# A change to a kernel

A Trainium2 kernel in raw Bass. Each change is traced through the code before it is run; then its result is given, and at the end why.

## The inputs

From the reference program:

~~~python
kernel_name = 'mk_gnn_ffn_d1_gnn_r8_e10ea5'
~~~

The reference program's inputs, by name, type and shape:

~~~text
x: float32 [3750, 256]
src: int32 [120000]
dst: int32 [120000]
edge_type_8: int32 [120000]
L0_gnn_conv_weights: float32 [8, 4, 256, 64]
L0_gnn_attn_l: float32 [8, 4, 64]
L0_gnn_attn_r: float32 [8, 4, 64]
L0_gnn_h_bias: float32 [256]
L0_ffn_Wr: float32 [256, 8]
L0_ffn_br: float32 [8]
L0_ffn_ln_g: float32 [8, 256]
L0_ffn_ln_b: float32 [8, 256]
L0_ffn_W1: float32 [8, 256, 1024]
L0_ffn_b1: float32 [8, 1024]
L0_ffn_W2: float32 [8, 1024, 256]
L0_ffn_b2: float32 [8, 256]
~~~

## The kernel

This version passes the check below. Parts that the changes do not touch are left out, as marked.

~~~python
from contextlib import ExitStack
import numpy as np
import concourse.bass as bass
import concourse.mybir as mybir
F32 = mybir.dt.float32
I32 = mybir.dt.int32
U32 = mybir.dt.uint32
ALU = mybir.AluOpType
ACT = mybir.ActivationFunctionType
AX = mybir.AxisListType
P = 128
N_NODES = 3750
N_EDGES = 120000
D = 256
HEADS = 4
# ... lines 16 to 18 left out
HID = 1024
TILES = -(-N_NODES // P)
ROWS = TILES * P
KD = D // P
# ... lines 23 to 41 stand in the diff
GBUFS = 3
AHEAD = 3
LBP = 67
LBJ = EBLOCKS // LBP
assert LBP * LBJ == EBLOCKS
SLOT_TILE = 256
NODE_BUF = (GROUPS - 3) % GBUFS
assert NODE_BUF == 2
BATCHES_R = ((0, 6), (6, 16), (16, TILES))
# ... lines 51 to 58 left out
assert HALVES_OF[FIRST3:].count(2) == N_BIG and HALVES_OF[FIRST3:].count(1) == N_SMALL
assert 2 * P * BATCHES_R[0][1] - EXPERTS * (P - 1) > (EARLY1 - 1) * P
assert 2 * P * BATCHES_R[1][1] - EARLY1 * P - EXPERTS * (2 * P - 1) > (EARLY2 - 1) * 2 * P
# ... lines 62 to 66 left out
IN_LAST = N_NODES - (TILES - 1) * P
# ... lines 68 to 74 left out
C_ID, C_IOTA, C_MASKU, C_SELH, C_IOTA8, C_MASKB, C_THR, C_NUMBER, C_TILE, C_SELHT, C_TRI, C_HEAD, C_SLOT = (
# ... lines 76 to 79 left out
def constants():
    c = np.zeros((P, C_W), np.float32)
    p = np.arange(P)
    c[:, C_ID:C_ID + P] = np.eye(P)
    c[:, C_IOTA:C_IOTA + P] = p[None, :]
    c[:, C_MASKU:C_MASKU + GU] = p[:, None] // HEADS == np.arange(GU)[None, :]
    c[:, C_SELH:C_SELH + HEADS] = p[:, None] % HEADS == np.arange(HEADS)[None, :]
    c[:, C_IOTA8:C_IOTA8 + RELS] = np.arange(RELS)[None, :]
    c[:, C_MASKB:C_MASKB + GB] = p[:, None] // (HEADS * BLK) == np.arange(GB)[None, :]
    c[:, C_NUMBER] = p
    c[:, C_THR:C_THR + TILES - 1] = P * (np.arange(TILES - 1)[None, :] + 1)
    c[:, C_TILE:C_TILE + TILES - 1] = np.arange(TILES - 1)[None, :]
    c[:HEADS, C_SELHT:C_SELHT + P] = p[None, :] % HEADS == np.arange(HEADS)[:, None]
    c[:, C_TRI:C_TRI + P] = p[:, None] < p[None, :]
    for k in range(KD):
        c[:, C_HEAD + k * HEADS:C_HEAD + (k + 1) * HEADS] = (k * P + p[:, None]) // HD == np.arange(HEADS)[None, :]
    c[:, C_SLOT:C_SLOT + N_SLOT] = np.arange(N_SLOT)[None, :]
    c[:, C_NODE] = p < IN_LAST
    for k in range(2):
        c[:, C_AWAY + k] = np.where(p < IN_LAST, 0, NO_ROW + k * P + p)
    return c
# ... lines 101 to 108 stand in the diff
    def start(self, base):
        self.base, self.n = base, 0
    def __call__(self, ins):
        ins.then_inc(self.sem, 1)
        self.n += 1
        self.eng.wait_ge(self.sem, self.base + self.n)
def wait_apart(pool, sem, value, carrier):
    pool.wait_ge(sem, value)
    pool.sem_inc(carrier, 1)
def mean_var(dve, step, stats, mean, var):
    even, odd = stats[:, :, 1], stats[:, :, 4]
    dve.tensor_tensor(mean, even, odd, ALU.subtract)
# ... lines 121 to 125 left out
def load_records(nc, sp, sb, edges, meta, g, landed, of=range(GB)):
    edge_rows = edges.rearrange("t h c e -> (t h) (c e)")
    for b in of:
        if b % 4 == 0:
            starts = nc.values_load_multi_w_load_instructions(
                sb["pair_row"][0:1, bass.ds(g, 1), b:b + 4].rearrange("a g b -> a (g b)"), engines=(mybir.EngineType.SP,),
                min_val=0, max_val=(CHUNK_ROWS - BLK) * HEADS)[1]
        at = starts[b % 4]
        sp.dma_start(meta[b * BLK * HEADS:(b + 1) * BLK * HEADS], edge_rows[bass.ds(at, BLK * HEADS), :]).then_inc(landed, 16)
def records_to_rows(dve, sb, meta, rows, g, ready, value):
    dst, src, typ = (meta[:, k * UNIT:(k + 1) * UNIT] for k in range(3))
    dve.scalar_tensor_tensor(rows[:, 0], src, float(RELS), typ, ALU.mult, ALU.add)
    dve.tensor_copy(rows[:, 2], typ)
    dve.tensor_scalar(rows[:, 1], dst, sb["tile_off"][:, bass.ds(g, 1)], None, ALU.add).then_inc(ready, 1)
    dve.wait_ge(ready, value)
def record_marks(dve, sb, rows, g, r):
    cat, reset = sb["cat"], sb["reset"]
    dve.tensor_scalar(cat[:, r, 2:4], rows[:, 1, 0:UNIT:UNIT - 1], 64.0, sb["tile_of"][:, bass.ds(g, 1)], ALU.mult, ALU.add)
# ... lines 144 to 148 left out
def type_column(dve, sb, ps, r):
    iota8 = sb["cst"][:, C_IOTA8:C_IOTA8 + RELS]
    return dve.tensor_tensor(sb["typeT"][:, r], ps[:, 2 * P:3 * P:HEADS].unsqueeze(2).to_broadcast([P, GU, RELS]),
                             iota8.unsqueeze(1).to_broadcast([P, GU, RELS]), ALU.is_equal)
# ... lines 153 to 155 left out
def node_stage(nc, sb, x, conv, conv_t, attn, attn_rows, edges, numbers_dram, feats, slots_x, cst_dram, bias, xb_dram):
    with ExitStack() as ctx:
        def t(name, shape, dt=F32):
            return ctx.enter_context(nc.sbuf_tensor(name, shape, dt))
        def sem(name):
            return ctx.enter_context(nc.semaphore(name))
# ... lines 162 to 164 left out
        BATCHES = ((0, LEAD + 1), (LEAD + 1, 14), (14, TILES))
        JOBS = [(i, pair) for pair in range(4) for i in range(LEAD)] + [(i, pair) for i in range(LEAD, TILES) for pair in range(4)]
        LAST_JOB = [max(n for n, job in enumerate(JOBS) if job[0] == i) for i in range(TILES)]
        xs = t("x_rows", [P, TILES, D])
        xb = t("x_biased", [P, TILES, D])
# ... lines 170 to 176 left out
        stats = t("stats", [P, TILES, 6])
        mean = t("mean", [P, TILES])
        std = t("std", [P, TILES])
        rstd = t("rstd", [P, TILES])
# ... lines 181 to 185 left out
        steps = TILES - 1
        last_i = t("last_i", [LBP, LBJ, 1], I32)
        last_f = t("last_f", [LBP, LBJ])
        below = t("below", [LBP, LBJ, steps])
# ... lines 190 to 205 stand in the diff
        x_in = [sem(f"x_in{b}") for b in range(len(BATCHES))]
        v_step = sem("v_step")
        var_ready, std_ready = sem("var_ready"), sem("std_ready")
        attn_ready, fold_ready, w_ready = sem("attn_ready"), sem("fold_ready"), sem("w_ready")
# ... lines 210 to 212 left out
        xh_ready, xT_ready, xT_copied = sem("xh_ready"), sem("xT_ready"), sem("xT_copied")
        pair_ready = sem("pair_ready")
        copied_act, copied_dve = sem("copied_act"), sem("copied_dve")
        row_stored = [sem(f"row_stored{q}") for q in range(LEAD)]
# ... lines 217 to 222 stand in the diff
        feats_tiles = feats.rearrange("(n r) w -> n (r w)", r=RELS)
        x_tiles = x.rearrange("(t p) f -> p t f", p=P)
        last_of = edges[0:EBLOCKS * BLK].rearrange("(p j k) h c e -> p j k h c e", j=LBJ, k=BLK)[:, :, BLK - 1, 0, 0, UNIT - 1:UNIT]
        PLAN0 = 8
        COLUMNS = [PLAN0 + 7 + 4 * g for g in range(AHEAD)]
        def on_act(n):
            return n < 16 or n % 2 == 0
        def act_done(n):
            return sum(on_act(m) for m in range(n + 1))
# ... lines 232 to 245 left out
        with nc.Block() as block:
            @block.sync
            def _(sp):
                sp.dma_start(attn_c[:], attn.rearrange("(k p) a -> p k a", p=P)).then_inc(attn_in, 16)
                sp.dma_start(cst[:], cst_dram).then_inc(cst_in, 16)
                lo, hi = BATCHES[0]
                sp.dma_start(xs[:, lo:hi], x_tiles[:, lo:hi]).then_inc(x_in[0], 16)
                for pair in range(4):
                    of = slice(2 * pair, 2 * pair + 2)
# ... lines 255 to 257 left out
                    else:
                        sp.dma_start(attn_all[:, pair - 1].rearrange("p r s c -> p (r s c)"),
                                     attn_rows[pair - 1:pair, :].to_broadcast([P, 4 * D])).then_inc(rows_in[pair - 1], 16)
# ... lines 261 to 263 left out
                for b, (lo, hi) in enumerate(BATCHES[1:], 1):
# ... lines 265 to 267 left out
                sp.dma_start(bias_all[:], bias.to_broadcast([P, D])).then_inc(bias_in, 16)
                sp.dma_start(numbers[:], numbers_dram).then_inc(last_in, 16)
                for i in range(TILES):
                    if i == TILES - 1:
# ... lines 272 to 279 left out
                    lo = RELS - 2 if i == TILES - 1 else 0
# ... lines 281 to 287 left out
                        lo, hi = BATCHES[b]
                        sp.wait_ge(xb_ready, b + 1)
                        sp.dma_start(xb_dram.rearrange("(t p) f -> p t f", p=P)[:, lo:hi], xb[:, lo:hi]).then_inc(xb_stored, 16)
# ... lines 291 to 297 stand in the diff
                sp.wait_ge(part_stored, 16)
                for q in range(LEAD):
                    sp.wait_ge(row_stored[q], 16 * (TILES // LEAD))
# ... lines 301 to 303 left out
            def _(pool):
                pool.memset(acc[:], 0.0).then_inc(acc_zero, 1)
                pool.wait_ge(bias_in, 16)
                for b, (lo, hi) in enumerate(BATCHES):
# ... lines 308 to 313 left out
            def _(dve):
                step = Chain(dve, v_step)
                def norms(b):
# ... lines 317 to 322 left out
                    dve.sem_inc(var_ready, 1)
# ... lines 324 to 327 left out
                def normalise(i):
                    if i >= 2:
                        dve.wait_ge(xT_ready, i - 1)
                    dve.tensor_scalar(xh[:, i % 2], xs[:, i], mean[:, i:i + 1], rstd[:, i:i + 1],
                                      ALU.subtract, ALU.mult).then_inc(xh_ready, 1)
                def count_blocks():
                    dve.wait_ge(last_in, 32)
                    step(dve.tensor_copy(last_f[:], last_i[:].rearrange("p j o -> p (j o)")))
                    step(dve.tensor_tensor(below[:], last_f[:].unsqueeze(2).to_broadcast([LBP, LBJ, steps]),
                                           cst[0:LBP, C_THR:C_THR + steps].unsqueeze(1).to_broadcast([LBP, LBJ, steps]),
                                           ALU.is_lt))
                    dve.tensor_reduce(belows[:], below[:].rearrange("p j d -> p d j"), AX.X, ALU.add).then_inc(counts_ready, 1)
# ... lines 340 to 357 stand in the diff
                        dve.wait_ge(rowsT_ready, g)
                    records_to_rows(dve, sb, meta[:, g % 2], rows, g, rows_ready, g + 1)
                    step(record_marks(dve, sb, rows, g, g))
                    scale_marks(dve, sb, g)
                def columns_of(g):
                    dve.wait_ge(rowsT_ready, g + 1)
                    type_column(dve, sb, psW, g)
                    index_columns(dve, sb, psW, g)
                def first_logit_columns():
                    dve.wait_ge(fold_ready, 1)
                    for k in range(KD):
                        ins = dve.tensor_copy(wext[:, k, 0:2, D:W], psW[:, k * 16:k * 16 + 16].rearrange("p (r c) -> p r c", r=2))
                    ins.then_inc(w_ready, 1)
                def logit_columns(pair):
                    of = slice(2 * pair, 2 * pair + 2)
# ... lines 373 to 376 left out
                    for k in range(KD):
                        step(dve.tensor_tensor(product[:], wext[:, k, of, 0:D].unsqueeze(2).to_broadcast([P, 2, 2, D]),
                                               attn_all[:, pair - 1], ALU.mult))
                        ins = dve.tensor_reduce(wext[:, k, of, D:W].rearrange("p r (s h) -> p r s h", s=2),
                                                product[:].rearrange("p r s (h c) -> p r s h c", h=HEADS), AX.X, ALU.add)
# ... lines 382 to 384 left out
                dve.memset(ones[:], 1.0)
# ... lines 386 to 389 left out
                dve.tensor_scalar(pad_row[:, D:D + 1], cst[:, C_NUMBER:C_NUMBER + 1], float(ROWS), None, ALU.add).then_inc(pad_ready, 1)
                for k in range(KD):
                    ins = dve.tensor_tensor(attn_d[:, k], attn_c[:, k, 0:4].unsqueeze(2).to_broadcast([P, 4, HEADS]),
                                            cst[:, C_HEAD + k * HEADS:C_HEAD + (k + 1) * HEADS].unsqueeze(1).to_broadcast(
# ... lines 394 to 408 left out
                for i in range(LEAD, TILES):
# ... lines 410 to 412 left out
                    if i + 2 < TILES:
                        normalise(i + 2)
                    evacuate(dve, dve.tensor_copy, lambda n: not on_act(n), copied_dve, range(4 * i, 4 * i + 4))
                    if i == PLAN0 - 3:
                        count_blocks()
# ... lines 418 to 424 stand in the diff
                        columns_of(COLUMNS.index(i - 1))
            @block.scalar
            def _(act):
# ... lines 428 to 444 left out
                for i in range(LEAD, TILES):
# ... lines 446 to 451 left out
            def _(pe):
# ... lines 453 to 459 left out
                def fold():
                    pe.wait_ge(wt_in, 16 * KD)
                    for k in range(KD):
                        for r in range(2):
                            at = k * 16 + r * 2 * HEADS
                            for c in range(KD):
                                ins = pe.matmul(psW[:, at:at + 2 * HEADS], wt[:, c, r, k * P:(k + 1) * P],
# ... lines 467 to 497 left out
                for i in range(LEAD, TILES):
                    pe.wait_ge(xT_copied, i + 1)
                    for pair in range(4):
                        features(4 * i + pair)
                        if pair == 0 and i - 1 in COLUMNS:
                            g = COLUMNS.index(i - 1)
                            pe.wait_ge(rows_ready, g + 1)
                            for k in range(3):
                                ins = pe.transpose(psW[:, k * P:(k + 1) * P], rows[:, k], ident)
                            ins.then_inc(rowsT_ready, 1)
                        if pair == 1 and i + 1 < TILES:
                            turn(i + 1)
                    if i == PLAN0 - 2:
                        pe.wait_ge(counts_ready, 1)
# ... lines 512 to 518 stand in the diff
            return ctx.enter_context(nc.sbuf_tensor(name, shape, dt))
        def psum(name, shape):
            return ctx.enter_context(nc.psum_tensor(name, shape, F32))
        def sem(name):
            return ctx.enter_context(nc.semaphore(name))
        cst, acc, er_sb, pair_tile, pair_row = sb["cst"], sb["acc"], sb["er"], sb["pair_tile"], sb["pair_row"]
        ident = cst[:, C_ID:C_ID + P]
        iota = cst[:, C_IOTA:C_IOTA + P]
        masku = cst[:, C_MASKU:C_MASKU + GU]
        selh = cst[:, C_SELH:C_SELH + HEADS]
        selht = cst[0:HEADS, C_SELHT:C_SELHT + P]
        meta = t("meta", [P, 3 * UNIT], I32)
# ... lines 531 to 533 left out
        hot = t("hot", [P, GBUFS, GU, P])
        hotT = t("hotT", [P, 2, QUAD * P])
# ... lines 536 to 556 left out
        SLOTS_Q = GU // QUAD
        LAG = 3
        PQ = QUAD // BLK
        meta_in = sem("meta_in")
        gath_in = [sem(f"gath_in{r}") for r in range(GBUFS)]
# ... lines 562 to 565 left out
        exp_ready, scaled, sum_ready, sum_used = sem("exp_ready"), sem("scaled"), sem("sum_ready"), sem("sum_used")
        scaled_act = sem("scaled_act")
# ... lines 568 to 570 left out
        def quads(g):
            if not isinstance(g, int):
                return SLOTS_Q
            return SIZES[g] // PQ if 0 <= g < GROUPS else 0
        def pairs_before(g):
            return BASES[g] if isinstance(g, int) else g * GB - SHORT
        def quads_before(g):
            return BASES[g] // PQ if isinstance(g, int) else g * SLOTS_Q - SHORT // PQ
        def bank(g, b, r):
            return ((BASES[g] if isinstance(g, int) else GB * r - SHORT) + b) % BANKS
        def landed(g, r, n):
            if isinstance(g, int):
                return 16 * BLK * sum(SIZES[r:g + 1:GBUFS])
            return 16 * BLK * GB * (n + 1) - (16 * BLK * SHORT if r == 0 else 0)
        def freed(g, j):
            if isinstance(g, int):
                return BASES[g - GBUFS] + min(PQ * j + PQ, SIZES[g - GBUFS])
            return pairs_before(g - GBUFS) + PQ * j + PQ
        def tiles_of(engine, g, j, n):
            numbers = pair_tile[0:1, bass.ds(g, 1), PQ * j:PQ * (j + n)].rearrange("a g b -> a (g b)")
            return nc.values_load_multi_w_load_instructions(
                numbers, engines=(engine,), min_val=0, max_val=TILES - 1,
                skip_runtime_bounds_check_because="a pair's tile is a count of TILES - 1 comparisons")[1]
        def each_period(eng, body, first, last_loop):
            for g in range(first):
                body(g, g % GBUFS, g // GBUFS)
            loops = (last_loop + 1 - first) // GBUFS
            with eng.Fori(0, loops) as i:
                for k in range(first, first + GBUFS):
                    body(i * GBUFS + k, k % GBUFS, i + k // GBUFS)
            for g in range(first + GBUFS * loops, GROUPS + 1):
                body(g, g % GBUFS, g // GBUFS)
        def there(g):
            return not isinstance(g, int) or 0 <= g < GROUPS
# ... lines 605 to 617 stand in the diff
                load_records(nc, sp, sb, edges, meta, AHEAD, meta_in)
                def period(g, r, n):
                    if there(g + AHEAD + 1):
                        sp.wait_ge(rows_ready, g + 1)
                        load_records(nc, sp, sb, edges, meta, g + AHEAD + 1, meta_in)
                each_period(sp, period, 2, GROUPS - AHEAD - 2)
                sp.dma_start(sb["wr_sb"][:], wr.rearrange("(k p) e -> p k e", p=P)).then_inc(sb["small_in"], 16)
                sp.dma_start(sb["br_all"][:], br.to_broadcast([P, EXPERTS])).then_inc(sb["small_in"], 16)
                sp.wait_ge(sum_ready, BASES[LAST2])
                sp.wait_ge(gath_in[LAST % GBUFS], landed(LAST, LAST % GBUFS, 0))
                x_tiles = xb.rearrange("(t p) f -> p t f", p=P)
                for b, (lo, hi) in enumerate(BATCHES_R):
                    sp.dma_start(rows_of_nodes(sb)[:, lo:hi], x_tiles[:, lo:hi]).then_inc(sb["x_in"][b], 16)
            @block.gpsimd
            def _(pool):
                def gather_features(g, r, n):
                    if not there(g):
                        return
                    if not isinstance(g, int) or g >= AHEAD:
                        wait_apart(pool, idx_ready, g - (AHEAD - 1), carrier)
                    for j in range(quads(g)):
                        if not isinstance(g, int) or g >= GBUFS:
                            wait_apart(pool, sum_ready, freed(g, j), carrier)
# ... lines 641 to 647 stand in the diff
                def meta_rows(g, r):
                    dve.wait_ge(meta_in, 16 * GB * (g - (AHEAD - 1)))
                    records_to_rows(dve, sb, meta, rows, g, rows_ready, g - (AHEAD - 1))
                    step(record_marks(dve, sb, rows, g, r))
# ... lines 652 to 656 left out
                def pick_right(g, r, b):
                    half = GU // 2
                    units = half if not isinstance(g, int) or g else SIZES[0] * BLK
                    us = slice(b * half, b * half + units)
                    dve.wait_ge(er_done, quads_before(g) + min(quads(g), (b + 1) * SLOTS_Q // 2))
                    all4 = er_all[:, 0:units * RELS * HEADS].rearrange("p (u h r) -> p u h r", u=units, r=RELS)
                    step(dve.tensor_tensor(all4, psE[:, 0:units * RELS * HEADS].rearrange("p (u h r) -> p u h r", r=RELS, h=HEADS),
                                           typeT[:, r, us].unsqueeze(2).to_broadcast([P, units, HEADS, RELS]), ALU.mult))
                    dve.tensor_reduce(er_e[:, us], all4, AX.X, ALU.add).then_inc(picked, 1)
# ... lines 666 to 673 left out
                def chunk_maxima(g, r):
# ... lines 675 to 679 left out
                    dve.tensor_tensor(spread[:], cat[:, r].unsqueeze(2).to_broadcast([P, 5, GU]),
                                      masku.unsqueeze(1).to_broadcast([P, 5, GU]), ALU.mult).then_inc(spread_ready, 1)
                def chain_maxima(g):
# ... lines 683 to 685 left out
                    used = SIZES[g] * BLK if isinstance(g, int) else GU
# ... lines 687 to 691 left out
                    step(dve.tensor_scalar(no_go[:, 0:GU], go_on[:, 0:GU], 1.0, BIG, ALU.subtract, ALU.mult))
                    step(dve.tensor_scalar(single[:, 0:GU], single[:, 0:GU], 1.0, BIG, ALU.subtract, ALU.mult))
# ... lines 694 to 703 left out
                    step(dve.tensor_tensor(phi_log[:], r_last[:, 0:1], yz[:, 0, 0:1], ALU.subtract))
# ... lines 705 to 708 left out
                def shifts(g, r):
# ... lines 710 to 716 left out
                    dve.tensor_tensor(dn[:], psS[:, S_ET:S_ET + UNIT], seg[:, 1], ALU.subtract).then_inc(dn_ready, 1)
# ... lines 718 to 722 left out
                def scale(g, r, j):
                    if j >= quads(g) or by_act(g, j):
                        return
                    feat = gath[:, r, j * QUAD:(j + 1) * QUAD, 0:D].rearrange("p u (h d) -> p u h d", h=HEADS)
                    alpha = psA[:, r * P + j * QUAD * HEADS:r * P + (j + 1) * QUAD * HEADS].rearrange("p (u h) -> p u h", h=HEADS)
                    dve.tensor_tensor(feat, feat, alpha.unsqueeze(3).to_broadcast([P, QUAD, HEADS, HD]),
                                      ALU.mult).then_inc(scaled, 1)
                def add(g, j, r, into):
                    if j >= quads(g):
                        return
                    for b in range(PQ * j, PQ * j + PQ):
                        dve.wait_ge(sum_ready, pairs_before(g) + b + 1)
                        dve.tensor_tensor(into[b % PQ], into[b % PQ], psP[:, bank(g, b, r), 0:FW], ALU.add).then_inc(sum_used, 1)
                        dve.wait_ge(sum_used, pairs_before(g) + b + 1)
                def carry_over(g, into):
                    dve.tensor_tensor(into[:, D:FW], into[:, D:FW], phi[:], ALU.mult)
                    feat = into[:, 0:D].rearrange("p (h d) -> p h d", h=HEADS)
                    step(dve.tensor_tensor(feat, feat, phi[:].unsqueeze(2).to_broadcast([P, HEADS, HD]), ALU.mult))
# ... lines 741 to 743 left out
                used = SIZES[0] * BLK
                assert used <= GU // 2
# ... lines 746 to 748 left out
                dve.sem_inc(picked, 1)
# ... lines 750 to 752 left out
                def last_period(g, r, ra):
# ... lines 754 to 756 left out
                    sums4, sums5 = load_tiles(a, 4)
                    add(a, 3, ra, sums3)
                    chain_maxima(g)
                    add(a, 4, ra, sums4)
                    sums6, sums7 = load_tiles(a, 6)
                    shifts(g, r)
                    add(a, 5, ra, sums5)
                    add(a, 6, ra, sums6)
                    sums0, sums1 = load_tiles(g, 0)
                    dve.wait_ge(exp_ready, g + 1)
                    scale(g, r, 0)
                    scale(g, r, 1)
                    add(a, 7, ra, sums7)
                    carry_over(g, sums0[0])
                    add(g, 0, r, sums0)
                    scale(g, r, 3)
                    add(g, 1, r, sums1)
                    scale(g, r, 5)
                    for j in range(2, SLOTS_Q, 2):
                        for k, sums in enumerate(load_tiles(g, j)):
                            add(g, j + k, r, sums)
                def period(g, r, n):
                    if not there(g):
                        return
                    if isinstance(g, int) and g == LAST:
                        last_period(g, r, (r - 1) % GBUFS)
                        return
                    if not isinstance(g, int) or 1 <= g <= LAST_LOOP + 1:
# ... lines 785 to 787 left out
                    a, ra, rn = g - 1, (r - 1) % GBUFS, (r + 1) % GBUFS
                    sums2, sums3 = load_tiles(a, 2)
                    add(a, 2, ra, sums2)
                    scale(a, ra, 4)
                    chunk_maxima(g, r)
# ... lines 793 to 807 stand in the diff
                    sums0, sums1 = load_tiles(g, 0)
                    if there(g + AHEAD):
                        meta_rows(g + AHEAD, r)
                    add(a, 7, ra, sums7)
                    carry_over(g, sums0[0])
                    scale(g, r, 1)
# ... lines 814 to 816 left out
                    scale(g, r, 2)
# ... lines 818 to 820 left out
                    scale(g, r, 3)
                    if isinstance(g, int) and g == LAST2:
                        sums2, = load_tiles(g, 2, 1)
                        add(g, 2, r, sums2)
                    if there(g + 1):
                        logits(g + 1, rn, n if r < GBUFS - 1 else n + 1)
                    assert isinstance(g, int) or step.n == STEPS, step.n
                each_period(dve, period, 2, LAST_LOOP)
            @block.scalar
            def _(act):
                def one_hot(g, r, j):
                    if j >= quads(g):
                        return
                    if j == 0 and (not isinstance(g, int) or g >= AHEAD):
                        act.wait_ge(idx_ready, g - (AHEAD - 1))
                    if not isinstance(g, int) or g >= GBUFS:
                        act.wait_ge(sum_ready, freed(g, j))
                    for k in range(QUAD):
                        u = j * QUAD + k
                        ins = act.activation(hot[:, r, u], iota, ACT.Square, bias=ndlT[:, r, u:u + 1])
                    ins.then_inc(squared, 1)
                    act.wait_ge(squared, quads_before(g) + j + 1)
                    act.activation(hot[:, r, j * QUAD:(j + 1) * QUAD], hot[:, r, j * QUAD:(j + 1) * QUAD], ACT.Relu,
                                   bias=1.0, scale=-1.0).then_inc(hot_ready, 1)
                def copy(g, j):
                    if j >= quads(g):
                        return
                    act.wait_ge(hotT_ready, quads_before(g) + j + 1)
                    act.copy(hotT[:, j % 2], psOT[:]).then_inc(hotT_copied, 1)
                one_hot(0, 0, 0)
                for j in range(1, SLOTS_Q):
                    one_hot(0, 0, j)
                    copy(0, j - 1)
                one_hot(1, 1, 0)
                copy(0, SLOTS_Q - 1)
# ... lines 856 to 867 stand in the diff
                    for s in range(SLOTS_Q):
                        if s == 4:
                            act.wait_ge(dnT_ready, g + 1)
                            act.activation(phi[:], psS[:, S_PHI:S_PHI + HEADS], ACT.Exp)
                            act.activation(psA[:, r * P:(r + 1) * P], psS[:, S_DT:S_DT + P], ACT.Exp)
                            act.activation(gath[:, r, :, D:FW], psS[:, S_DT:S_DT + P].rearrange("p (u h) -> p u h", h=HEADS),
                                           ACT.Exp).then_inc(exp_ready, 1)
                        if s + 3 < SLOTS_Q:
                            one_hot(g + 1, (r + 1) % GBUFS, s + 3)
                        else:
                            one_hot(g + 2, (r + 2) % GBUFS, s + 3 - SLOTS_Q)
                        if s + 2 < SLOTS_Q:
# ... lines 880 to 885 stand in the diff
                            if by_act(g, j):
                                scale(g, r, j)
                each_period(act, period, 3, LAST_LOOP)
            @block.tensor
            def _(pe):
# ... lines 891 to 895 left out
                def turn(g, r, j):
                    if j >= quads(g):
                        return
                    pe.wait_ge(hot_ready, quads_before(g) + j + 1)
                    if j or not isinstance(g, int) or g > 0:
                        pe.wait_ge(hotT_copied, quads_before(g) + j)
                    for k in range(QUAD):
                        ins = pe.transpose(psOT[:, k * P:(k + 1) * P], hot[:, r, j * QUAD + k], ident)
                    ins.then_inc(hotT_ready, 1)
                tables_of = {}
                def load_tables(g, j, n=2):
                    if 0 <= j < quads(g):
                        at = [er_sb[:, bass.ds(d, 1), :].rearrange("p a c -> p (a c)")
                              for d in tiles_of(mybir.EngineType.PE, g, j, n)]
                        for k in range(n):
                            tables_of[j + k] = at[PQ * k:PQ * k + PQ]
                def right_logits(g, j):
# ... lines 913 to 918 left out
                    pe.wait_ge(hotT_copied, quads_before(g) + j + 1)
                    if j == SLOTS_Q // 2:
                        pe.wait_ge(picked, g * 2 + 1)
                    for k in range(QUAD):
                        u = j * QUAD + k
                        ins = pe.matmul(psE[:, u * W % 512:u * W % 512 + W], hotT[:, j % 2, k * P:(k + 1) * P],
                                        tables[k // BLK], start=True, stop=True)
                    ins.then_inc(er_done, 1)
                def total(g, r, j):
# ... lines 928 to 934 stand in the diff
                        if not isinstance(g, int) or pairs_before(g) + b >= BANKS:
                            pe.wait_ge(sum_used, pairs_before(g) + (b - BANKS + 1))
                        for u in range(b * BLK, (b + 1) * BLK):
                            ins = pe.matmul(psP[:, bank(g, b, r), 0:FW], hot[:, r, u], gath[:, r, u],
                                            start=u % BLK == 0, stop=u % BLK == BLK - 1)
                        ins.then_inc(sum_ready, 1)
                for j in range(SLOTS_Q):
                    turn(0, 0, j)
                    right_logits(0, j - 1)
                right_logits(0, SLOTS_Q - 1)
# ... lines 945 to 960 left out
                def last_period(g, r, ra):
                    a = g - 1
                    total(a, ra, 3)
                    pe.wait_ge(e_ready, g + 1)
                    pe.transpose(psS[:, S_ET:S_ET + P], e_sb[:, 1], ident).then_inc(eT_ready, 1)
                    total(a, ra, 4)
                    spread_of(g)
                    total(a, ra, 5)
                    chain_of(g)
                    total(a, ra, 6)
                    shift_of(g)
                    total(a, ra, 7)
                    for j in range(SLOTS_Q):
                        total(g, r, j)
                def period(g, r, n):
                    if not there(g):
                        return
                    if isinstance(g, int) and g == LAST:
                        last_period(g, r, (r - 1) % GBUFS)
                        return
                    def slot(s):
                        if s + 2 < SLOTS_Q:
                            turn(g + 1, (r + 1) % GBUFS, s + 2)
                        else:
                            turn(g + 2, (r + 2) % GBUFS, s + 2 - SLOTS_Q)
                        if s + 1 < SLOTS_Q:
# ... lines 987 to 989 left out
                        if s < SLOTS_Q - LAG:
                            total(g - 1, (r - 1) % GBUFS, s + LAG)
                        else:
                            total(g, r, s - (SLOTS_Q - LAG))
# ... lines 994 to 1016 left out
def route_expert_stage(nc, sb, experts1, experts2, b2, slots_x, out):
    with ExitStack() as ctx:
        def t(name, shape, dt=F32):
            return ctx.enter_context(nc.sbuf_tensor(name, shape, dt))
        def sem(name):
            return ctx.enter_context(nc.semaphore(name))
        NB = len(BATCHES_R)
        SIZE = [hi - lo for lo, hi in BATCHES_R]
        BT = max(SIZE)
        E = EXPERTS
# ... lines 1027 to 1030 left out
        cst, acc = sb["cst"], sb["acc"]
# ... lines 1032 to 1040 left out
        ones = t("ones_r", [P, P])
# ... lines 1042 to 1052 left out
        placed = t("placed_r", [P, 2, BT, E])
# ... lines 1054 to 1057 left out
        keep = [t(f"keep{b}", [P, E, SIZE[b] + 1]) for b in range(NB)]
# ... lines 1059 to 1143 left out
        with nc.Block() as block:
            @block.sync
            def _(sp):
# ... lines 1147 to 1152 left out
                def load_w2(n, e):
                    sp.dma_start(w2buf[:, n % W_BUFS], experts2[bass.ds(e * P, P), :]).then_inc(w2_in[n % W_BUFS], 16)
                    sp.dma_start(b2_all[:, n % W_BUFS], b2[bass.ds(e, 1), :].to_broadcast([P, D])).then_inc(w2_in[n % W_BUFS], 16)
# ... lines 1156 to 1206 left out
            def _(pool):
# ... lines 1208 to 1216 left out
                def add(n):
                    if n == 0:
                        pool.wait_ge(out_stored[0], 16)
                    if n == FIRST2:
                        pool.wait_ge(out_stored[1], 16)
                    if n == FIRST3:
                        pool.wait_ge(out_stored[2], 32)
                    if n > 0:
                        pool.wait_ge(y_added[1 - n % 2], added_before[1 - n % 2][n] * 16)
                    for j in range(HALVES_OF[n]):
                        wait_apart(pool, y_scaled, halves_before[n] + j + 1, carrier)
                        pool.indirect_dma_start(out, bass.IndirectOffsetOnAxis(ap=node[:, n % RING, j], axis=0), yrow[:, n % 2, j], None,
                                                compute_op=ALU.add).then_inc(y_added[n % 2], 16)
                pool.memset(ones[:], 1.0).then_inc(ones_ready, 1)
# ... lines 1231 to 1245 left out
            def _(pe):
# ... lines 1247 to 1269 left out
                def counts(b):
# ... lines 1271 to 1274 left out
                    pe.matmul(psC[:, E * nt:E * nt + E], ones[:], cum[b][:, :, nt], start=True, stop=True).then_inc(counted, 1)
# ... lines 1276 to 1284 left out
                def first_layer(n, of=range(KH)):
# ... lines 1286 to 1289 left out
                    for m in of:
                        g, at = divmod(m, together)
                        before = groups_before[n] + g - BANKS
                        if at == 0 and before >= 0:
                            pe.wait_ge(h_used, sum(group_sizes[:before + 1]))
# ... lines 1295 to 1366 left out
            def _(act):
# ... lines 1368 to 1374 left out
                def normalise(b, i):
# ... lines 1376 to 1378 left out
                    act.activation(xn[:, n, :, 0:D], xs[:, n].unsqueeze(1).to_broadcast([P, 2, D]), ACT.Identity,
                                   bias=off[:, b, i:i + 1], scale=scl[:, b, 1, i:i + 1]).then_inc(xn_ready, 1)
                def weigh(b):
                    nt = SIZE[b]
                    act.wait_ge(second_ready, b + 1)
                    act.activation(second[:, 0:nt], second[:, 0:nt], ACT.Tanh, scale=0.5).then_inc(second_made, 1)
# ... lines 1385 to 1448 left out
            def _(dve):
                step = Chain(dve, v_step)
                flat = "p e t -> p (e t)"
                def iota(nt):
                    return cst[:, C_IOTA8:C_IOTA8 + E].unsqueeze(1).to_broadcast([P, nt, E])
                def mean_pair(p):
                    t = slice(2 * p, 2 * p + 2)
                    part = acc[:, t, 0:D].rearrange("p t (h d) -> p t h d", h=HEADS)
                    dve.tensor_tensor(part, part, rden[:, t].unsqueeze(3).to_broadcast([P, 2, HEADS, HD]), ALU.mult).then_inc(mean_done, 1)
# ... lines 1458 to 1477 left out
                def moments(b):
# ... lines 1479 to 1482 left out
                    dve.sem_inc(var_ready, 1)
# ... lines 1484 to 1490 left out
                def choose(b):
# ... lines 1492 to 1505 left out
                    dve.tensor_tensor(second[:, 0:nt], top[:, 1, 0:nt], top[:, 0, 0:nt], ALU.subtract).then_inc(second_ready, 1)
# ... lines 1507 to 1513 left out
                    dve.sem_inc(mask_ready, 1)
                def place(b):
# ... lines 1516 to 1534 left out
                    dve.sem_inc(counts_read, 1)
# ... lines 1536 to 1595 left out
                dve.sem_inc(even_ready, 1)
# ... lines 1597 to 1608 left out
                inverse(slice(BATCHES_R[0][1], TILES))
                dve.sem_inc(rden_ready, 1)
# ... lines 1611 to 1614 left out
                dve.sem_inc(table_ready, 1)
# ... lines 1616 to 1633 left out
                for n in range(N):
# ... lines 1635 to 1638 left out
                    if n == 0:
# ... lines 1640 to 1642 left out
                        dve.sem_inc(table_ready, 1)
# ... lines 1644 to 1653 left out
                    if n == 5:
                        hand_out(units, FIRST3 + N_BIG, N_SMALL, 1)
                        dve.sem_inc(table_ready, 1)
                    results(n)
def build(nc, ins, out):
# ... lines 1659 to 1661 left out
    with ExitStack() as ctx:
        def keep(name, shape, dt=F32):
            return ctx.enter_context(nc.sbuf_tensor(name, shape, dt))
        sb = {
            "cst": keep("cst", [P, C_W]),
            "er": keep("er", [P, TILES, RELS * HEADS]),
# ... lines 1668 to 1675 stand in the diff
            "ndlT": keep("ndlT", [P, GBUFS, GU]),
            "wr_sb": keep("wr_sb", [P, KD, EXPERTS]),
# ... lines 1678 to 1683 stand in the diff
        sb["small_in"] = ctx.enter_context(nc.semaphore("small_in"))
        sb["x_in"] = [ctx.enter_context(nc.semaphore(f"x_in_r{b}")) for b in range(len(BATCHES_R))]
        edge_stage(nc, sb, ins["edges"], feats, xb, ins["wr"], ins["br"])
        route_expert_stage(nc, sb, ins["experts1"], ins["experts2"], ins["b2"], slots_x, out)
def kernel(x, src, dst, edge_type_8, L0_gnn_conv_weights, L0_gnn_attn_l, L0_gnn_attn_r, L0_gnn_h_bias, L0_ffn_Wr,
# ... lines 1689 to 1691 left out
    def padded(a, rows, fill=0):
        a = np.asarray(a)
        return np.concatenate([a, np.full((rows - a.shape[0],) + a.shape[1:], fill, a.dtype)])
    def chunks(a, fill):
        return padded(a, CHUNK_ROWS * UNIT, fill).reshape(CHUNK_ROWS, UNIT)
    def columns(a, chunk):
        return np.asarray(a).reshape(EXPERTS, chunk, P).transpose(0, 2, 1)
    w1 = np.asarray(L0_ffn_W1).reshape(EXPERTS, KD, P, HID).transpose(0, 2, 1, 3).reshape(EXPERTS, P, KD * HID)
    w2 = np.asarray(L0_ffn_W2).reshape(EXPERTS, KH, P, D).transpose(0, 2, 1, 3).reshape(EXPERTS, P, KH * D)
    experts1 = np.concatenate([w1, columns(L0_ffn_ln_g, KD), columns(L0_ffn_ln_b, KD), columns(L0_ffn_b1, KH)], 2)
    arrays = {
        "x": padded(x, ROWS),
        "edges": np.repeat(np.stack([chunks(dst, ROWS), chunks(src, 0), chunks(edge_type_8, 0)], 1)[:, None], HEADS, 1),
        "conv": np.asarray(L0_gnn_conv_weights).transpose(2, 0, 1, 3).reshape(D, RELS * D),
        "conv_t": np.asarray(L0_gnn_conv_weights).transpose(1, 3, 0, 2).reshape(D, RELS * D)[:, 0:2 * D],
        "attn": np.stack([np.asarray(L0_gnn_attn_l).reshape(RELS, D), np.asarray(L0_gnn_attn_r).reshape(RELS, D)], 1).reshape(
            RELS * 2, D).T,
        "attn_rows": np.stack([np.asarray(L0_gnn_attn_l).reshape(RELS, D), np.asarray(L0_gnn_attn_r).reshape(RELS, D)], 1)[2:].reshape(
            3, 4 * D),
        "bias": np.asarray(L0_gnn_h_bias).reshape(1, D),
        "wr": np.asarray(L0_ffn_Wr),
        "br": np.asarray(L0_ffn_br).reshape(1, EXPERTS),
        "experts1": experts1.reshape(EXPERTS * P, E1_W),
        "experts2": w2.reshape(EXPERTS * P, KH * D),
        "b2": np.asarray(L0_ffn_b2),
        "consts": constants(),
        "numbers": pair_numbers(),
    }
    arrays = {name: np.ascontiguousarray(a) for name, a in arrays.items()}
    nc = bacc.Bacc("TRN2", target_bir_lowering=False, num_devices=1)
    ins = {name: nc.dram_tensor(f"in_{name}", a.shape, mybir.dt.from_np(a.dtype), kind="ExternalInput").ap()
           for name, a in arrays.items()}
# ... lines 1724 to 1727 left out
~~~

## The check

Each version is built for the chip and then run in the instruction-level simulator with its race detector on. The run must end, and the outputs must be finite and agree with the reference within bounds. A version can fail by a data race, a semaphore race, a deadlock, NaN or inf, wrong values, a read of memory that it has not written, or a refusal by the build. The simulator fills memory that was never written with NaN and refuses most reads of bytes that still belong to an earlier tile. The race detector takes semaphore waits and drains, with what follows from them, as order. Queue order serves between TensorE's matmuls and transposes, except in the row-tile case below; on another engine it does not order a compute instruction's write after an earlier compute instruction's read, whatever the distance. It also counts as data races, when nothing orders them, two engines on one PSUM bank and 32-partition quadrant, reads included; two matmuls from different row tiles of one tiling mode into one bank and quadrant; and two Pool instructions in which different Q7 cores both read or both write the same 16 partitions, the cores being counted from each operand's start partition. A wait on an engine's compute instruction covers its earlier compute instructions. Most reads of SBUF or PSUM bytes last written under another tensor's name are refused, padding included.

## Change 1, to the kernel above

~~~diff
--- before.py
+++ after.py
@@ -23,19 +23,20 @@
 KH = HID // P
 FW = D + HEADS
 UNIT = 128
-BLK = 2
+BLK = 1
 EBLOCKS = -(-N_EDGES // (BLK * UNIT))
 CHUNK_ROWS = (EBLOCKS + 1) * BLK
 PAIRS = EBLOCKS + TILES - 1
-GB = 16
+GB = 32
 GU = GB * BLK
 assert GU * HEADS == P
-SIZES = [4] + [GB] * ((PAIRS - 18) // GB) + [14]
+SIZES = [8] + [GB] * ((PAIRS + 1 - 40) // GB) + [20, 12]
 SHORT = GB - SIZES[0]
 GROUPS = len(SIZES)
 BASES = [sum(SIZES[:g]) for g in range(GROUPS)]
-assert sum(SIZES) == PAIRS and all(n % 2 == 0 and 0 < n <= GB for n in SIZES)
+assert sum(SIZES) == PAIRS + 1 and all(n % 4 == 0 and 0 < n <= GB for n in SIZES)
 QUAD = 4
+ROW_AT = 32
 BIG = 1.0e38
 EPS = 1e-5
 SLOPE = 0.2
@@ -101,8 +102,8 @@
 def pair_numbers():
     n = np.full((GROUPS, GB), PAIRS, np.float32)
     for g in range(GROUPS):
-        n[g, :SIZES[g]] = BASES[g] + np.arange(SIZES[g])
-    return np.broadcast_to(n.reshape(1, GROUPS * GB), (TILES - 1, GROUPS * GB))
+        n[g, :SIZES[g]] = np.minimum(BASES[g] + np.arange(SIZES[g]), PAIRS)
+    return np.broadcast_to(n.reshape(1, GROUPS * GB), (ROW_AT + 1, GROUPS * GB))
 class Chain:
     def __init__(self, eng, sem):
         self.eng, self.sem, self.base, self.n = eng, sem, 0, 0
@@ -190,16 +191,17 @@
         belows = t("belows", [LBP, steps])
         ones = t("ones", [LBP, P])
         stair = t("stair", [steps, 1])
-        numbers = t("numbers", [steps, GROUPS * GB])
+        numbers = t("numbers", [ROW_AT + 1, GROUPS * GB])
         passed = t("passed", [steps, GROUPS * GB])
-        at_pair = t("at_pair", [P, GROUPS, GB])
-        row = t("row", [1, GROUPS * GB])
+        at_pair = t("at_pair", [P, GROUPS // 2, GB])
+        row = t("row", [ROW_AT + 1, GROUPS // 2 * GB])
         meta = t("meta_n", [P, 2, 3 * UNIT], I32)
         rows = t("rows_n", [P, 3, UNIT])
         psF = ctx.enter_context(nc.psum_tensor("psF", [P, BUFS, 2, 512], F32))
         psT = ctx.enter_context(nc.psum_tensor("psT", [P, 512], F32))
         psW = ctx.enter_context(nc.psum_tensor("psW", [P, 512], F32))
-        assert GROUPS * GB <= 512
+        PLACE = GROUPS // 2
+        assert 2 * PLACE == GROUPS and PLACE * GB <= 512
         cst_in, attn_in, last_in = sem("cst_in"), sem("attn_in"), sem("last_in")
         wt_in, w_in = sem("wt_in"), [sem(f"w_in{pair}") for pair in range(4)]
         rows_in = [sem(f"rows_in{pair}") for pair in range(1, 4)]
@@ -217,6 +219,7 @@
         meta_in = [sem(f"meta_in_n{g}") for g in range(AHEAD)]
         rows_ready, rowsT_ready = sem("rows_ready_n"), sem("rowsT_ready_n")
         pairs_ready = sem("pairs_ready")
+        psW_read = sem("psW_read")
         counts_ready, counted, passed_ready, placed = sem("counts_ready"), sem("counted"), sem("passed_ready"), sem("placed")
         er_sb, cst, acc = sb["er"], sb["cst"], sb["acc"]
         ident = cst[:, C_ID:C_ID + P]
@@ -291,7 +294,7 @@
                     if 0 <= i + 5 - COLUMNS[0] < 4 * AHEAD:
                         g, part = divmod(i + 5 - COLUMNS[0], 4)
                         if i + 5 == COLUMNS[0]:
-                            sp.wait_ge(pairs_ready, 1)
+                            sp.wait_ge(pairs_ready, 2)
                         if g >= 2 and part == 0:
                             sp.wait_ge(rows_ready, g - 1)
                         load_records(nc, sp, sb, edges, meta[:, g % 2], g, meta_in[g], range(part * GB // 4, (part + 1) * GB // 4))
@@ -340,18 +343,21 @@
                 def pass_pairs():
                     dve.wait_ge(counted, 1)
                     step(dve.tensor_tensor(stair[:], psW[0:steps, 0:1], cst[0:steps, C_NUMBER:C_NUMBER + 1], ALU.add))
-                    dve.tensor_scalar(passed[:], numbers[:], stair[:], None, ALU.is_gt).then_inc(passed_ready, 1)
-                def place_pairs():
-                    dve.wait_ge(placed, 1)
-                    flat = sb["pair_tile"][:].rearrange("p g b -> p (g b)")
-                    dve.tensor_copy(flat, psW[0:1, 0:GROUPS * GB])
-                    step(dve.tensor_tensor(row[:], numbers[0:1], psW[0:1, 0:GROUPS * GB], ALU.subtract))
-                    dve.tensor_scalar(sb["pair_row"][:].rearrange("p g b -> p (g b)"), row[:], float(BLK * HEADS), None,
+                    dve.tensor_scalar(passed[:], numbers[0:steps], stair[:], None, ALU.is_gt).then_inc(passed_ready, 1)
+                def place_pairs(half):
+                    here = slice(half * PLACE * GB, (half + 1) * PLACE * GB)
+                    groups = slice(half * PLACE, (half + 1) * PLACE)
+                    dve.wait_ge(placed, half + 1)
+                    flat = sb["pair_tile"][:].rearrange("p g b -> p (g b)")[:, here]
+                    dve.tensor_copy(flat, psW[0:1, 0:PLACE * GB])
+                    dve.tensor_tensor(row[ROW_AT:], numbers[ROW_AT:, here], psW[ROW_AT:ROW_AT + 1, 0:PLACE * GB], ALU.subtract)
+                    step(dve.tensor_tensor(at_pair[:], psW[:, 0:PLACE * GB].rearrange("p (g b) -> p g b", b=GB),
+                                           cst[:, C_MASKB:C_MASKB + GB].unsqueeze(1).to_broadcast([P, PLACE, GB]), ALU.mult))
+                    dve.sem_inc(psW_read, 1)
+                    dve.tensor_scalar(sb["pair_row"][:].rearrange("p g b -> p (g b)")[:, here], row[ROW_AT:], float(BLK * HEADS), None,
                                       ALU.mult).then_inc(pairs_ready, 1)
-                    step(dve.tensor_tensor(at_pair[:], psW[:, 0:GROUPS * GB].rearrange("p (g b) -> p g b", b=GB),
-                                           cst[:, C_MASKB:C_MASKB + GB].unsqueeze(1).to_broadcast([P, GROUPS, GB]), ALU.mult))
-                    step(dve.tensor_reduce(sb["tile_of"][:], at_pair[:], AX.X, ALU.add))
-                    step(dve.tensor_scalar(sb["tile_off"][:], sb["tile_of"][:], -float(P), None, ALU.mult))
+                    step(dve.tensor_reduce(sb["tile_of"][:, groups], at_pair[:], AX.X, ALU.add))
+                    step(dve.tensor_scalar(sb["tile_off"][:, groups], sb["tile_of"][:, groups], -float(P), None, ALU.mult))
                 def rows_of(g):
                     dve.wait_ge(meta_in[g], 16 * GB)
                     if g:
@@ -418,7 +424,9 @@
                     if i == PLAN0 - 1:
                         pass_pairs()
                     if i == PLAN0 + 1:
-                        place_pairs()
+                        place_pairs(0)
+                    if i == PLAN0 + 3:
+                        place_pairs(1)
                     if i in COLUMNS:
                         rows_of(COLUMNS.index(i))
                     if i - 1 in COLUMNS:
@@ -512,7 +520,10 @@
                         pe.matmul(psW[0:steps, 0:2], belows[:], ones[:, 0:2], start=True, stop=True).then_inc(counted, 1)
                     if i == PLAN0:
                         pe.wait_ge(passed_ready, 1)
-                        pe.matmul(psW[:, 0:GROUPS * GB], ones[0:steps, :], passed[:], start=True, stop=True).then_inc(placed, 1)
+                        pe.matmul(psW[:, 0:PLACE * GB], ones[0:steps, :], passed[:, 0:PLACE * GB], start=True, stop=True).then_inc(placed, 1)
+                    if i == PLAN0 + 2:
+                        pe.wait_ge(psW_read, 1)
+                        pe.matmul(psW[:, 0:PLACE * GB], ones[0:steps, :], passed[:, PLACE * GB:], start=True, stop=True).then_inc(placed, 1)
 def edge_stage(nc, sb, edges, feats, xb, wr, br):
     with ExitStack() as ctx:
         def t(name, shape, dt=F32):
@@ -605,13 +616,22 @@
         LAST_LOOP = GROUPS - 4
         LAST, LAST2 = GROUPS - 1, GROUPS - 2
         ACT_SCALES = [(LAST2, j) for j in range(3, SIZES[LAST2] // PQ)] + [(LAST, j) for j in range(2, SIZES[LAST] // PQ, 2)]
-        ACT_AT = {quad: n + 1 for n, quad in enumerate(ACT_SCALES)}
+        ACT_Q = (6, 7)
+        ACT_AT = {quad: n + 1 + (LAST2 - 1) * len(ACT_Q) for n, quad in enumerate(ACT_SCALES)}
         def by_act(g, j):
-            return isinstance(g, int) and (g, j) in ACT_AT
+            if isinstance(g, int) and (g == 0 or g >= LAST2):
+                return (g, j) in ACT_AT
+            return j in ACT_Q
+        def act_scaled(g, j):
+            if isinstance(g, int) and g >= LAST2:
+                return ACT_AT[g, j]
+            return (g - 1) * len(ACT_Q) + ACT_Q.index(j) + 1
         def scaled_quads(g, j):
+            if isinstance(g, int) and g == 0:
+                return j + 1
             if not isinstance(g, int) or g < LAST2:
-                return quads_before(g) + j + 1
-            return quads_before(g) + j + 1 - sum(quad <= (g, j) for quad in ACT_SCALES)
+                return quads_before(g) + j + 1 - (g - 1) * len(ACT_Q) - sum(q <= j for q in ACT_Q)
+            return quads_before(g) + j + 1 - (LAST2 - 1) * len(ACT_Q) - sum(quad <= (g, j) for quad in ACT_SCALES)
         with nc.Block() as block:
             @block.sync
             def _(sp):
@@ -641,7 +661,7 @@
                         for u in range(j * QUAD, (j + 1) * QUAD):
                             pool.indirect_dma_start(gath[:, r, u], None, feats,
                                                     bass.IndirectOffsetOnAxis(ap=idxT[:, r, u:u + 1], axis=0)).then_inc(gath_in[r], 16)
-                each_period(pool, gather_features, GBUFS + 1, GROUPS - 2)
+                each_period(pool, gather_features, GBUFS + 1, GROUPS - 3)
             @block.vector
             def _(dve):
                 step = Chain(dve, v_step)
@@ -793,15 +813,15 @@
                     add(a, 3, ra, sums3)
                     scale(a, ra, 5)
                     sums4, sums5 = load_tiles(a, 4)
+                    add(a, 4, ra, sums4)
                     chain_maxima(g)
                     if there(g + 1):
                         pick_right(g + 1, rn, 0)
-                    add(a, 4, ra, sums4)
                     scale(a, ra, 6)
                     scale(a, ra, 7)
+                    add(a, 5, ra, sums5)
                     sums6, sums7 = load_tiles(a, 6)
                     shifts(g, r)
-                    add(a, 5, ra, sums5)
                     add(a, 6, ra, sums6)
                     dve.wait_ge(exp_ready, g + 1)
                     scale(g, r, 0)
@@ -856,12 +876,14 @@
                 for j in range(2):
                     one_hot(1, 1, j + 1)
                     copy(1, j)
-                def scale(g, r, j):
-                    for u in range(j * QUAD, (j + 1) * QUAD):
+                def scale(g, r, j, halves=(0, 1)):
+                    half = QUAD // 2
+                    for u in range(j * QUAD + halves[0] * half, j * QUAD + (halves[-1] + 1) * half):
                         for h in range(HEADS):
                             feat = gath[:, r, u, h * HD:(h + 1) * HD]
                             ins = act.activation(feat, feat, ACT.Copy, scale=gath[:, r, u, D + h:D + h + 1])
-                    ins.then_inc(scaled_act, 1)
+                    if halves[-1] == 1:
+                        ins.then_inc(scaled_act, 1)
                 def period(g, r, n):
                     if not there(g):
                         return
@@ -880,6 +902,10 @@
                             copy(g + 1, s + 2)
                         else:
                             copy(g + 2, s + 2 - SLOTS_Q)
+                        if s >= 4 and (not isinstance(g, int) or 0 < g < LAST2):
+                            if s == 4:
+                                act.wait_ge(exp_ready, g + 1)
+                            scale(g, r, ACT_Q[s // 2 - 2], (s % 2,))
                     if isinstance(g, int) and g >= LAST2:
                         act.wait_ge(exp_ready, g + 1)
                         for j in range(quads(g)):
@@ -928,7 +954,7 @@
                     if j >= quads(g):
                         return
                     if by_act(g, j):
-                        pe.wait_ge(scaled_act, ACT_AT[g, j])
+                        pe.wait_ge(scaled_act, act_scaled(g, j))
                     else:
                         pe.wait_ge(scaled, scaled_quads(g, j))
                     for b in range(PQ * j, PQ * j + PQ):
@@ -1668,8 +1694,6 @@
             "acc": keep("acc", [P, TILES, FW]),
             "tile_of": keep("tile_of", [P, GROUPS]),
             "tile_off": keep("tile_off", [P, GROUPS]),
-            "pair_tile": keep("pair_tile", [1, GROUPS, GB], I32),
-            "pair_row": keep("pair_row", [1, GROUPS, GB], I32),
             "reset": keep("reset", [P, GBUFS, UNIT + 1]),
             "cat": keep("cat", [P, GBUFS, 5]),
             "idxT": keep("idxT", [P, GBUFS, GU], I32),
@@ -1678,6 +1702,8 @@
             "br_all": keep("br_all", [P, EXPERTS]),
             "typeT": keep("typeT", [P, GBUFS, GU, RELS]),
         }
+        pair_table = keep("pair_table", [ROW_AT + 1, GROUPS, GB], I32)
+        sb["pair_tile"], sb["pair_row"] = pair_table[0:1], pair_table[ROW_AT:]
         node_stage(nc, sb, ins["x"], ins["conv"], ins["conv_t"], ins["attn"], ins["attn_rows"], ins["edges"], ins["numbers"], feats, slots_x,
                    ins["consts"], ins["bias"], xb)
         sb["gath"] = keep("gath", [P, GBUFS, GU, FW])
~~~

### Trace

1. Hunks in diff order.
 - Constants: `BLK` 2→1, `GB` 16→32, new `SIZES`, `ROW_AT = 32`.
 - `pair_numbers`: capped at `PAIRS`, 33 rows.
 - Node buffers: `numbers`, `row` get 33 partitions; `at_pair` holds half the groups; `PLACE`.
 - Semaphore `psW_read`; SP waits `pairs_ready` 2.
 - `pass_pairs`, `place_pairs(half)`, its two calls, two matmuls into `psW`.
 - Edge stage: `ACT_Q`, `by_act`, `act_scaled`, `scaled_quads`; gather loop bound; DVE `add` order; ACT half-quad `scale` in its slots; PE wait on `act_scaled`.
 - `pair_table` [33, GROUPS, GB] replaces two tables.

2. Sizes. `EBLOCKS` = ceil(120000/128) = 938 = 67·14, so the `LBP` assert holds. `TILES` = 30, `PAIRS` = 967. `SIZES` = [8] + 29·[32] + [20, 12], sum 968 = `PAIRS + 1`, all multiples of 4. `GROUPS` = 32, `NODE_BUF` = 29 % 3 = 2, `PLACE` = 16, 16·32 = 512: one PSUM bank exactly, which the Trainium skill's PSUM page gives as the limit of one matmul output.

3. Does the extra pair read out of bounds? Number 967 has passed 29 tiles, so its row is (967−29)·4 = 3752, equal to `max_val=(CHUNK_ROWS - BLK) * HEADS` = 938·4. That chunk is all padding: dst 3840, local index 3840−29·128 = 128, so Square then Relu gives a zero one-hot. Its gather source is row 0, finite. It contributes zero.

4. `place_pairs(0)`: copy to `pair_tile`, subtraction into `row[32:]`, then `step(...)` of `at_pair`. The wait on that step covers the two earlier instructions, so `pair_row` reads a finished `row`, and `dve.sem_inc(psW_read, 1)` follows all three reads of `psW`. PE's second matmul waits for it. In half 1, `row` and `at_pair` are rewritten after the half-0 reduce and scalar steps, whose waits cover the readers. All operands of the row instructions begin at partition 32; `numbers[32]` is loaded by the DMA, since `numbers_dram` has 33 rows. `psW` row 32 is written by the 128-column matmul.

5. Node-stage hang? SP at i = 10 waits `pairs_ready` 2, reached by DVE at i = 11. PE sends `placed` 2 at the end of i = 10, after `psW_read` from DVE i = 9. SP's wait stands after the store of row tile 10, and tile 11's row buffer depends on a store issued earlier. First use of `tile_off` is at i = 15. No cycle here.

6. Group arithmetic. `PQ` = 4; quads are 2, 8…8, 5, 3. `quads_before(1)` = 8−24/4 = 2, right. The gather loop: first 4, bound 29, (30−4)//3 = 8 trips, groups 4..27, then literal 28..32, so the short group 30 is never symbolic. DVE's loop is 2..28, ACT's 3..26, SP's 2..25. Bank rotation: a loop trip moves 96 pairs; the old trip moved 48, and any `BANKS` dividing 48 divides 96.

7. Scale counts. Group 1, j = 0: 2+1−0 = 3, the third DVE scale. Group 2, j = 0: 10+1−2 = 9 = 2+6+1. Group 30, j = 0: 234+1−58 = 177 = 2+29·6+1. Group 31, j = 0: 239+1−58−2 = 180 after 2+174+3. ACT: group 29's quad 7 gives 28·2+2 = 58, and the first `ACT_AT` is 1+58 = 59. Slots 4,5 do quad 6, 6,7 do quad 7; only the second half increments. All agree.

8. Does ACT scale unlanded features or race? It waits `exp_ready` g+1, its own Exp, which itself follows `dnT_ready` and so the logits of that group. The weights `D + h` come from that Exp. PE waits `scaled_act`; the refill waits `sum_ready` after that matmul, so the buffer is not overwritten early.

9. Cycle between ACT and PE? In period g, ACT slot 5 one-hots wait for totals of g−1 quad 0, done in PE period g−1. PE's total of quad 6 and 7 falls in the next period at slots 3 and 4, after ACT has finished that period. This one closes.

10. Order of `add`. A total of quad j now spans four pairs, and its last waits for `sum_used` of pair 4j+3−BANKS. Moved adds 4 and 5 come earlier than before, and their totals need `scale(a, ra, 4)` and 5, issued earlier still. In `last_period`, PE does total 3, eT, total 4, `spread_of`; DVE does add 3, then `chain_maxima`, then add 4. Total 4 of group 30 exists (5 quads). Its last pair needs base + 20 − BANKS adds; add 3 has given base + 16. With BANKS of 4 this goes through; with 3 PE would wait, already in total 3, for add 3 behind `chunk_maxima`, a hang. `BANKS` is in left-out lines. The old code needed only 2.

11. Can 4 banks exist? Visible edge tensors: `psE` (mod 512), `psOT` (512), `psA` (384), `psS`; a place for the row transposes is not shown. Four banks for `psP` are possible only if those transposes share one of these. That remains open. The period's own PE order between total 3 and eT is also left out.

12. Short groups: `pick_right` of 30 and 31 takes min with `quads(g)` and reads stale but earlier-written `psE` columns. `load_tiles` beyond the size reads padded entries of `pair_table`, which are written. Register use doubles to 8 per load, at most about 12 live; the limit is not shown.

13. Weighing: all printed counts, waits and bounds close. The riskiest new access is ACT's in-place scaling of quads 6 and 7, closed by `exp_ready` and `pe.wait_ge(scaled_act, act_scaled(g, j))`. The remaining concern is a hang through PSUM banks in `last_period`, which depends on an unseen number. The forecast is a pass, with deadlock as the main alternative.

Verdict before the run: it passes the check (chance of passing: 62 in 100).

### Result

The version was refused by the build.

~~~text
negative_wait: it waits on a semaphore against a negative constant, or a register that may be negative, for which a chip waits for ever: leave such a wait out: ['PE_tmp_13821', 'PE_tmp_13904', 'PE_tmp_13962', 'PE_tmp_14194', 'PE_tmp_14260', 'PE_tmp_14289', 'PE_tmp_14423', 'PE_tmp_14504', 'PE_tmp_14562', 'PE_tmp_14788', 'PE_tmp_14850', 'PE_tmp_14877', 'PE_tmp
loaded_wait: it waits on a semaphore against a value that is loaded from memory and that nothing bounds; a chip waits for ever on a negative one: load it with value_load(min_val=, max_val=), which asserts them, or wait against max(value, 0): ['PE_tmp_13821', 'PE_tmp_13904', 'PE_tmp_13962', 'PE_tmp_14194', 'PE_tmp_14260', 'PE_tmp_14289', 'PE_tmp_14423', 'PE_tmp_14504', 'PE_tmp_14562', 'PE_tmp_14788', 'PE_tmp_14850', 'PE_tmp_14877', 'PE_tmp
~~~

## Trying a fix

Both lines of the message list the same PE registers, and both lists are cut. The printed numbers fall in threes: 13821, 13904, 13962, then 14194, 14260, 14289. This fits the `scaled` waits of `total` in a symbolic period: quads 3, 4, 5 of `g - 1`, a gap for quads 6 and 7, which wait on `scaled_act`, then quads 0, 1, 2 of `g`. The change made `scaled_quads` subtract `(g - 1) * len(ACT_Q)` from `quads_before(g)`. The value, 8g - 6 + j + 1 - 2(g - 1), is positive, but `g` stands on both sides of a subtraction, so the build likely cannot bound the difference below. The repair must name `g` once, with the positive factor 6. Doing so in `scaled_quads` mends every such wait and keeps its count; `act_scaled` already names `g` once.

~~~diff
--- before.py
+++ after.py
@@ -631,5 +631,5 @@
                 return j + 1
             if not isinstance(g, int) or g < LAST2:
-                return quads_before(g) + j + 1 - (g - 1) * len(ACT_Q) - sum(q <= j for q in ACT_Q)
+                return g * (SLOTS_Q - len(ACT_Q)) + (len(ACT_Q) - SHORT // PQ + j + 1 - sum(q <= j for q in ACT_Q))
             return quads_before(g) + j + 1 - (LAST2 - 1) * len(ACT_Q) - sum(quad <= (g, j) for quad in ACT_SCALES)
         with nc.Block() as block:
~~~

The value is unchanged: 3 for group 1, quad 0, and 9 for group 2, quad 0, also for literal groups. With `g` at least 1 the smallest is 3, so one positive multiple plus a constant should be provably non-negative, as the waits on `quads_before` already are. No space or semaphore is added. The refusal came before the simulation, so a hang over `BANKS` in `last_period` or a race may still appear. Chance of passing: 77 in 100.

The patched version passed the check.

The run confirms that rewriting the `scaled_quads` return for loop groups is enough and that no hang or race stood behind the refusal; the patched version was not run on a chip. The patch keeps every wait value and gives up nothing: the program waits for the same counts, all positive before and after, so it only puts the value in a form that the build accepts. That the repair "must name `g` once" was too strict: the second line of the message also accepts a wait against `max(value, 0)`. That `act_scaled` could stay is confirmed too. Matching register numbers to quads stays a guess from their spacing, since the message names no source line.

## Why change 1 failed

The deciding rule comes from the message: a semaphore wait on a register that may be negative, or on a value loaded from memory that nothing bounds, is refused. The true value of the wait does not settle it; the build must be able to show the bound.

Before the change the wait in `total` used `quads_before(g) + j + 1` inside the register loop. It held one positive multiple of the loop's group, and it was accepted. If bounds are taken term by term, say for g from 1 to 28, the changed form reaches down to 8 − 5 − 54 < 0. That the builder works this way is inferred.

On a chip. The build refuses this version, so no program exists and nothing reaches a chip.

The trace in hindsight. Step 7 stopped short. It tested "Group 1, j = 0: 2+1−0 = 3" and other literal groups, and closed with "All agree". The numbers are right, and the patched version computes the same ones. The step took a correct integer value to settle a wait, and did not write out the symbolic branch, where `each_period` passes the register expression `i * GBUFS + k` as `g`.

Steps 10 to 12 left the bank count and register use open, and step 13 made a PSUM hang the main alternative. The patched version keeps those lines and passes, so neither is a fault under this check. Step 13 says that "all printed counts, waits and bounds close": the counts close, but the build could not bound the `scaled` waits in `total`.

To carry over. When a change alters a semaphore wait value inside a register loop, expand the expression with the loop register in it: a difference of two register terms can be refused as possibly negative although every actual value is positive.
